# A change to a kernel

A Trainium2 kernel in raw Bass. Each change is traced through the code before it is run; then its result is given, and at the end why.

## The inputs

The reference program's inputs, by name, type and shape:

~~~text
L0_attn_x: float32 [8, 1024, 256]
L0_attn_Wq: float32 [256, 256]
L0_attn_bq: float32 [256]
L0_attn_Wk: float32 [256, 256]
L0_attn_bk: float32 [256]
L0_attn_Wv: float32 [256, 256]
L0_attn_bv: float32 [256]
L0_attn_Wo: float32 [256, 256]
L0_attn_bo: float32 [256]
L0_attn_g1: float32 [256]
L0_attn_b1: float32 [256]
L0_attn_W1: float32 [256, 1024]
L0_attn_c1: float32 [1024]
L0_attn_W2: float32 [1024, 256]
L0_attn_c2: float32 [256]
L0_attn_g2: float32 [256]
L0_attn_b2: float32 [256]
L0_ffn_gate_w: float32 [8, 256]
L0_ffn_expert_w: float32 [8, 256, 256]
~~~

## The kernel

This version passes the check below. Parts that the changes do not touch are left out, as marked.

~~~python
from contextlib import ExitStack
import concourse.bass as bass
from concourse import mybir
from concourse.alu_op_type import AluOpType as ALU
ACT = mybir.ActivationFunctionType
F32 = mybir.dt.float32
F16 = mybir.dt.float16
BF16 = mybir.dt.bfloat16
AX = mybir.AxisListType
P = 128
W = 64
HD = 16
WS = 16.0
KONE = 256.0
NEG = -1.0e30
# ... lines 16 to 21 stand in the diff
        self.sem, self.per, self.credit = sem, per, credit
    def at(self, b, k):
        return b * self.per + (k + self.credit)
def build(nc, x, Wq, bq_c, Wk, bk_c, Wv, bv, Wo, bo, g1_c, b1, W1, c1_c, W2, c2, g2, b2, gateT, expT, b1_c, out):
    NB, S, D = x.shape
    F = W1.shape[1]
    E = gateT.shape[1]
    H = D // HD
    T = S // P
    DC = D // P
    FC = F // P
    HALF = S // 2
    TH = T // 2
    G = H // 4
# ... lines 36 to 47 stand in the diff
            return ctx.enter_context(nc.sbuf_tensor(name, shape, dt))
        def count(name, per, credit=0):
            return Count(ctx.enter_context(nc.semaphore(name)), per, credit)
        ident = sb("ident", [P, P], F32)
        mask = sb("mask", [P, 3, WIN], BF16)
        ones16 = sb("ones16", [P, P], F16)
# ... lines 54 to 58 left out
        ex_h, ex_l = sb("ex_h", [P, DC, E, D], F16), sb("ex_l", [P, DC, E, D], F16)
        dg_h, dg_l = sb("dg_h", [P, DC, P], F16), sb("dg_l", [P, DC, P], F16)
        rowb = sb("rowb", [P, D], F16)
        bqk = sb("bqk", [P, 4], F32)
        cols = sb("cols", [P, 2, DC], F32)
# ... lines 64 to 69 stand in the diff
        xnbo = sb("xnbo", [P, T, D], F32)
        res_r = sb("res_r", [P, T, D], F32)
        tr_h, tr_l = sb("tr_h", [P, DC, S], F16), sb("tr_l", [P, DC, S], F16)
        pool1 = sb("pool1", [P, 2, 4, S], F16)
        pool0 = sb("pool0", [P, 2, 8, HALF], F16)
        pool2 = sb("pool2", [P, 3 * 4 * QW], F32)
        q_s = sb("q_s", [P, H, S + 2 * W], F16)
        k_s = sb("k_s", [P, H // 2, S + 2 * W], F16)
        v_a = sb("v_a", [P, T, H, VW], F32)
        m_sb = sb("m_sb", [P, H, T], F32)
        mT = sb("mT", [4 * T, G, P], F16)
# ... lines 81 to 86 stand in the diff
        mv = sb("mv", [P, 3, T, 2], F32)
# ... lines 88 to 94 stand in the diff
        oT = pool0[:, :, :, :].rearrange("p a c t -> p (a c t)").bitcast(F32).rearrange("p (g t) -> p g t", g=G)
        prob = pool2[:, :].rearrange("p (s h q) -> p s h q", s=3, h=4)
# ... lines 97 to 103 stand in the diff
        SB, TB, OB, MB = bank[0:2], bank[2:4], bank[4:6], bank[6:8]
        QB = TB + MB
        wa_in, wb_in = count("wa_in", 0), count("wb_in", 0)
        prep_hi = count("prep_hi", 0)
        prep = count("prep", 0)
        pprep = count("pprep", 0)
        prep_mm = count("prep_mm", 0)
        x_in = count("x_in", 16)
        bn0, ag0, ve0, rs0, nm0 = (count(n, k) for n, k in (("bn0", T), ("ag0", T), ("ve0", 1), ("rs0", 1), ("nm0", 1)))
        xn_rdy = count("xn_rdy", T)
        xT_ps, xT_h, xT_l = count("xT_ps", 4), count("xT_h", 4), count("xT_l", 4)
# ... lines 115 to 122 stand in the diff
        res_st, res_in, out_st = count("res_st", 16), count("res_in", 16), count("out_st", 16, credit=1)
        S_ps, mx = count("S_ps", 2 * STEPS), count("mx", 2 * STEPS)
        mT_ps, mT_ev, mrow = count("mT_ps", G), count("mT_ev", G), count("mrow", 32 * G)
        mx_st = count("mx_st", 16 * G)
        ST_ps, ex_done, masked, pv = (count(n, k) for n, k in (("ST_ps", 2 * STEPS), ("exp_done", 2 * STEPS), ("masked", 2 * STEPS), ("pv", STEPS)))
# ... lines 128 to 131 left out
        u_ps, gel, g_hi, g_lo = (count(n, 2 * FC) for n in ("u_ps", "gel", "g_hi", "g_lo"))
        f_ps, bn2, ag2, ve2, rs2, f1 = (count(n, T) for n in ("f_ps", "bn2", "ag2", "ve2", "rs2", "f1"))
        f2 = count("f2", T, credit=1)
        passed = ctx.enter_context(nc.semaphore("passed"))
# ... lines 136 to 145 left out
        def _(sp):
# ... lines 147 to 155 left out
            def load_weights_b():
                for dst, src in (
# ... lines 158 to 162 left out
                    (rows[:, 0], c2.partition_broadcast(P)), (rows[:, 1], b1.partition_broadcast(P)),
                ):
                    sp.dma_start(dst, src).then_inc(wb_in.sem, 16)
# ... lines 166 to 171 stand in the diff
                    for half, (src, done) in enumerate(((qk_h, qk_hi), (qk_l, qk_lo))):
                        sp.wait_ge(done.sem, done.at(b, 4 * qk + 4))
                        sp.dma_start(pair_dram[half, 2 * qk:2 * qk + 2].rearrange("o p s -> p o s"),
                                     src[:, 2 * qk:2 * qk + 2, :]).then_inc(pair_st.sem, 16)
                    sp.wait_ge(pair_st.sem, pair_st.at(b, 32 * (qk + 1)))
                    for a in range(2):
                        for slot in range(3):
# ... lines 179 to 181 left out
                            dst = k_s[r:r + HD, :, W:W + S] if qk else q_s[r:r + HD, a:H:2, W:W + S]
                            sp.dma_start(dst, src).then_inc(stack.sem, 16)
                for a in range(2):
# ... lines 185 to 192 stand in the diff
                sp.wait_ge(out_st.sem, out_st.at(b, 0))
                sp.dma_start(res_r[:, :, :], res_dram[b]).then_inc(res_in.sem, 16)
            def max_rows(b, g):
                sp.wait_ge(mT_ev.sem, mT_ev.at(b, g + 1))
                sp.dma_start(max_dram[g].rearrange("h (t c) -> (h t) c", t=T), mT[:, g, :]).then_inc(mx_st.sem, 16)
                sp.wait_ge(mx_st.sem, mx_st.at(b, 16 * (g + 1)))
                for a in range(2):
                    r = W * a + 3 * HD
                    sp.dma_start(q_s[r:r + 1, 4 * g + a:4 * g + 4:2, W:W + S],
                                 max_dram[g:g + 1, a::2, :]).then_inc(mrow.sem, 16)
            def store_out(b):
                sp.wait_ge(f2.sem, f2.at(b, T))
                sp.dma_start(out_v[b], res_r[:, :, :]).then_inc(out_st.sem, 16)
            def turn(b, last):
                max_rows(b, 1)
                if not last:
                    load_x(b + 1)
                load_res(b)
# ... lines 211 to 227 stand in the diff
            turn(NB - 1, True)
            sp.wait_ge(out_st.sem, out_st.at(NB - 1, 16))
        @block.gpsimd
        def _(pool):
            done = 0
            def step(ins):
                nonlocal done
                ins.then_inc(pprep.sem, 1)
                done += 1
                pool.wait_ge(pprep.sem, done)
# ... lines 238 to 245 left out
            step(nc.gpsimd.memset(ident[:, :], 0.0))
            step(nc.gpsimd.memset(neghalf[:, :], -0.5))
            step(nc.gpsimd.affine_select(out=ident[:, :], in_=ident[:, :], compare_op=ALU.not_equal, fill=1.0,
                                         base=0, pattern=[[-1, P]], channel_multiplier=1))
            rstd(0, 0, ve0, rs0)
# ... lines 251 to 256 stand in the diff
            step(nc.gpsimd.memset(mask[:, :, :], 0.0))
            step(nc.gpsimd.memset(ones16[:, :], 1.0))
            step(nc.gpsimd.memset(rowb[:, :], 0.0))
            for r in (3 * HD, W + 3 * HD):
                q = r - HD
                step(nc.gpsimd.affine_select(out=k_s[q:q + 32, :, :], in_=k_s[q:q + 32, :, :], compare_op=ALU.not_equal,
                                             fill=KONE, base=-HD, pattern=[[0, H // 2], [0, S + 2 * W]],
                                             channel_multiplier=1))
            for a in range(2):
                part = mask[W * a:W * a + W, :, :]
                step(nc.gpsimd.affine_select(out=part, in_=part, compare_op=ALU.is_ge, fill=NEG, base=0,
# ... lines 268 to 273 stand in the diff
            def band(b, k):
                pool.wait_ge(ex_done.sem, ex_done.at(b, 2 * k + 2))
                pool.sem_inc(passed, 1)
                p = prob[:, k % 3, :, 0:2 * W]
                nc.gpsimd.affine_select(out=p, in_=p, compare_op=ALU.is_ge, fill=0.0, base=0,
                                        pattern=[[0, 4], [1, 2 * W]], channel_multiplier=-1).then_inc(masked.sem, 1)
                p = prob[:, k % 3, :, 2 * W:QW]
                nc.gpsimd.affine_select(out=p, in_=p, compare_op=ALU.is_ge, fill=0.0, base=0,
                                        pattern=[[0, 4], [-1, 2 * W]], channel_multiplier=1).then_inc(masked.sem, 1)
            def residual(b):
                pool.wait_ge(xn_rdy.sem, xn_rdy.at(b, T))
                nc.gpsimd.tensor_tensor(x_sb[:, :, :], x_sb[:, :, :], xn[:, :, :], ALU.add).then_inc(res_p.sem, 1)
                pool.wait_ge(res_p.sem, res_p.at(b, 1))
                nc.gpsimd.tensor_tensor(x_sb[:, :, :], x_sb[:, :, :], bc[:, 3:4, :].broadcast_to([P, T, D]),
                                        ALU.add).then_inc(res_p.sem, 1)
            def residual_attn(b, first=False):
                if not first:
# ... lines 291 to 296 stand in the diff
                    if k == 19 and not last:
                        rstd(b + 1, 0, ve0, rs0)
                if not last:
                    residual(b + 1)
# ... lines 301 to 306 stand in the diff
            residual(0)
# ... lines 308 to 313 stand in the diff
        @block.vector
        def _(dve):
            done = 0
            def step(ins, wait=False):
                nonlocal done
                ins.then_inc(prep.sem, 1)
                done += 1
                if wait:
                    dve.wait_ge(prep.sem, done)
# ... lines 323 to 344 left out
            def weights_c(t):
                low(w2_h[:, t], w2_l[:, t], SW2[:, t], 4 * DC + 1)
                c, w = t // TH, F // TH
                f = slice(t % TH * w, t % TH * w + w)
                low(w1_h[:, c, f], w1_l[:, c, f], SW1[:, c, f], 4 * DC + 2 + c)
            def weights_d():
                dve.wait_ge(pprep.sem, N_PPREP)
                step(nc.vector.tensor_tensor(rows[:, 0], rows[:, 0], rows[:, 1], ALU.add), wait=True)
                step(nc.vector.tensor_scalar(rowb[0:1, :], rows[0:1, 0], WS, None, ALU.mult))
                step(nc.vector.tensor_scalar(rows[32:33, 1], rows[32:33, 0], WS, None, ALU.mult), wait=True)
                step(nc.vector.tensor_copy(rowb[32:33, :], rows[32:33, 1]), wait=True)
                step(nc.vector.tensor_tensor(rowb[32:33, :], rows[32:33, 1], rowb[32:33, :], ALU.subtract))
                for c in range(DC):
                    step(nc.vector.tensor_scalar(ftmp[:, c, 0:P], ident[:, :], cols[:, 0, c:c + 1], None, ALU.mult), wait=True)
# ... lines 359 to 366 stand in the diff
                dve.wait_ge(x_in.sem, x_in.at(b, 16))
                for t in range(T):
                    bn(b, 0, t, x_sb[:, t, :], bn0, t)
                dve.wait_ge(bn0.sem, bn0.at(b, T))
                dve.sem_inc(passed, 1)
# ... lines 372 to 374 left out
                nc.vector.tensor_scalar(ve[:, 0, :], mv[:, 0, :, 1], EPS, None, ALU.add).then_inc(ve0.sem, 1)
# ... lines 376 to 384 left out
            def c2_stage(b, first=False):
# ... lines 386 to 401 left out
                nc.vector.tensor_reduce(mx8[:, 0, :], sc[:, :, :], AX.X, ALU.max).then_inc(onehot.sem, 1)
                dve.wait_ge(onehot.sem, onehot.at(b, 1))
                nc.vector.tensor_tensor(oh[:, :, :], sc[:, :, :], mx8[:, 0, :].unsqueeze(2).broadcast_to([P, T, E]),
                                        ALU.is_ge).then_inc(onehot.sem, 1)
                dve.wait_ge(onehot.sem, onehot.at(b, 2))
                iota_b = iota8[:, :].unsqueeze(1).broadcast_to([P, T, E])
                nc.vector.tensor_tensor(oh2[:, :, :], oh[:, :, :], iota_b, ALU.mult).then_inc(onehot.sem, 1)
                dve.wait_ge(onehot.sem, onehot.at(b, 3))
                nc.vector.tensor_reduce(mx8[:, 1, :], oh2[:, :, :], AX.X, ALU.min).then_inc(onehot.sem, 1)
                dve.wait_ge(onehot.sem, onehot.at(b, 4))
# ... lines 412 to 433 stand in the diff
                for pu in range(2):
                    u = 2 * j + pu
                    dve.wait_ge(S_ps.sem, S_ps.at(b, u + 1))
                    dve.sem_inc(passed, 1)
                    for i in range(2):
                        h = 4 * g + 2 * pu + i
                        ins = nc.vector.tensor_tensor_reduce(
                            out=SB[u % 2][:, i * WIN:i * WIN + WIN], in0=SB[u % 2][:, i * WIN:i * WIN + WIN], in1=mask[:, v, :], scale=1.0,
                            scalar=-3.0e38, op0=ALU.add, op1=ALU.max, accum_out=m_sb[:, h, t:t + 1])
                    ins.then_inc(mx.sem, 1)
# ... lines 444 to 487 left out
            def f_out(b, t):
# ... lines 489 to 492 left out
                nc.vector.scalar_tensor_tensor(out=res_r[:, t, :], in0=ftmp[:, t % 2, :], scalar=rs[:, 2, t:t + 1],
                                               in1=res_r[:, t, :], op0=ALU.mult, op1=ALU.add).then_inc(f2.sem, 1)
            def gelu_low(b, u):
                hf, c = divmod(u, FC)
                dve.wait_ge(g_hi.sem, g_hi.at(b, u + 1))
                nc.vector.tensor_tensor(gL[hf][:, c, :], g32[:, u % 2, :], gH[hf][:, c, :], ALU.subtract).then_inc(g_lo.sem, 1)
            def d_stage(b, last):
                for u in range(4):
                    hf, c = divmod(u, DC)
# ... lines 502 to 513 stand in the diff
                            max_cols(b + 1, 0)
                        maxima(b + 1, T + t)
                    f_out(b, t)
            def turn(b, last):
# ... lines 518 to 524 left out
                if not last:
                    xn_low(b + 1)
                b_stage(b)
                if last:
# ... lines 529 to 535 stand in the diff
            xn_low(0)
# ... lines 537 to 544 stand in the diff
                maxima(0, j)
            with dve.Fori(0, NB - 1) as b:
                turn(b, False)
            turn(NB - 1, True)
        @block.scalar
        def _(act):
            def high(hi, src):
                nc.scalar.activation(hi, src, ACT.Copy, scale=WS).then_inc(prep_hi.sem, 1)
# ... lines 553 to 559 left out
            def weights_b():
# ... lines 561 to 564 left out
                act.wait_ge(prep.sem, N_PREP_W1)
                for c in range(DC):
                    high(w1_h[:, c], SW1[:, c])
            def norm(b, i, src, dst, rdy, tiles=range(T)):
                for t in tiles:
                    nc.scalar.activation(dst[:, t, :], src[:, t, :], ACT.Identity, bias=nm[:, i, t:t + 1],
                                         scale=rs[:, i, t:t + 1]).then_inc(rdy.sem, 1)
            def xn_tile(b, t, first=False):
                if t == 0:
# ... lines 574 to 580 stand in the diff
                act.wait_ge(xT_ps.sem, xT_ps.at(b, u + 1))
                nc.scalar.activation(tr_h[:, c, hf * HALF:hf * HALF + HALF], MB[u % 2][:, :], ACT.Copy).then_inc(xT_h.sem, 1)
            def c2_stage(b):
                for u in range(8):
                    o, hf = divmod(u, 2)
# ... lines 586 to 592 stand in the diff
                    u = 2 * k + pu
                    act.wait_ge(ST_ps.sem, ST_ps.at(b, u + 1))
                    nc.scalar.activation(prob[:, k % 3, 2 * pu:2 * pu + 2, :], TB[u % 2][:, :].rearrange("p (h q) -> p h q", h=2),
                                         ACT.Exp, scale=EXP_SCALE).then_inc(ex_done.sem, 1)
            def heads_out(b, g, hf):
                act.wait_ge(pv.sem, pv.at(b, T * g + (5 if hf == 0 else T)))
                nc.scalar.activation(oT[:, g, hf * HALF:hf * HALF + HALF], OB[hf][:, :], ACT.Copy).then_inc(oT_ev.sem, 1)
# ... lines 600 to 605 left out
            def turn(b, last):
# ... lines 607 to 629 left out
                for u in range(4):
                    hf, c = divmod(u, DC)
                    act.wait_ge(nT_ps.sem, nT_ps.at(b, u + 1))
                    nc.scalar.activation(tr_h[:, c, hf * HALF:hf * HALF + HALF], MB[u % 2][:, :], ACT.Copy).then_inc(nT_h.sem, 1)
                for u in range(2 * FC):
# ... lines 635 to 637 left out
                    act.wait_ge(u_ps.sem, u_ps.at(b, u + 1))
                    if u >= 2:
                        act.wait_ge(g_lo.sem, g_lo.at(b, u - 1))
# ... lines 641 to 646 stand in the diff
            for u in range(4):
# ... lines 648 to 653 stand in the diff
            turn(NB - 1, True)
        @block.tensor
        def _(pe):
            pe.sem_inc(f2.sem, f2.credit)
            def b1_w1():
                pe.wait_ge(wb_in.sem, 16 * N_WB)
                for f in range(FC):
                    for c in range(DC):
                        mm = nc.tensor.matmul(MB[0][:, f:f + 1], SW1[:, c, f * P:f * P + P], cols[:, 1, c:c + 1],
                                              start=(c == 0), stop=(c == DC - 1))
                mm.then_inc(prep_mm.sem, 1)
            def triple(dst, lh, ll, rh, rl, start, stop):
                n = len(lh)
                for c in range(n):
                    nc.tensor.matmul(dst, lh[c], rh[c], start=start and c == 0, stop=False)
                    nc.tensor.matmul(dst, lh[c], rl[c], start=False, stop=False)
                for c in range(n):
                    mm = nc.tensor.matmul(dst, ll[c], rh[c], start=False, stop=stop and c == n - 1)
                return mm
# ... lines 673 to 684 left out
            def c2_stage(b, first):
                for u in range(8):
# ... lines 687 to 693 left out
                    mm = triple(QB[u % 4][:, :], [wqk_h[:, c, f] for c in range(DC)], [wqk_l[:, c, f] for c in range(DC)],
                                [tr_h[:, c, s] for c in range(DC)], [tr_l[:, c, s] for c in range(DC)], True, True)
                    mm.then_inc(qk_ps.sem, 1)
                for t in range(T):
                    if t >= 2:
                        pe.wait_ge(v_ev.sem, v_ev.at(b, 2 * (t - 1)))
                    elif not first:
                        pe.wait_ge(r1.sem, r1.at(b - 1, T))
                    s = slice(t * P, t * P + P)
# ... lines 703 to 720 stand in the diff
                    pe.wait_ge(stack.sem, stack.at(b, 16 * NSTACK))
                for pu in range(2) if half is None else (half,):
                    u = 2 * j + pu
                    if not first or u >= 2:
                        pe.wait_ge(mx.sem, mx.at(b, u - 1))
                    for i in range(2):
                        h = 4 * g + 2 * pu + i
                        for bl in range(2):
                            w0 = (2 * t + bl) * W
                            mm = nc.tensor.matmul(SB[u % 2][W * bl:W * bl + W, i * WIN:i * WIN + WIN],
                                                  q_s[:, h, W + w0:2 * W + w0], k_s[:, h // 2, w0:w0 + WIN],
                                                  start=True, stop=True)
                    mm.then_inc(S_ps.sem, 1)
            def max_cols(b, g):
                pe.wait_ge(mx.sem, mx.at(b, 2 * T * (g + 1)))
                nc.tensor.transpose(MB[g % 2][0:4 * T, 0:P], m_sb[:, 4 * g:4 * g + 4, :].rearrange("p h t -> p (h t)"),
                                    ident[:, :]).then_inc(mT_ps.sem, 1)
            def scores_t(b, k, pu):
                g, t = divmod(k, T)
                if t == 0 and pu == 0:
                    pe.wait_ge(mrow.sem, mrow.at(b, 32 * (g + 1)))
                u = 2 * k + pu
                if u >= 2:
                    pe.wait_ge(ex_done.sem, ex_done.at(b, u - 1))
                for i in range(2):
                    h = 4 * g + 2 * pu + i
                    mm = nc.tensor.matmul(TB[u % 2][:, i * QW:i * QW + QW], k_s[:, h // 2, W + t * P:W + t * P + P],
                                          q_s[:, h, t * P:t * P + QW], start=True, stop=True)
                mm.then_inc(ST_ps.sem, 1)
# ... lines 750 to 772 left out
            def b_stage(b, last):
                for s in range(T + 4):
# ... lines 775 to 787 left out
                    if 2 <= s < T + 2:
# ... lines 789 to 792 left out
                        for c in range(DC):
                            mm = nc.tensor.transpose(TB[t % 2][:, c * P:c * P + P], attn[:, t % 2, c * P:c * P + P], ident[:, :])
                        mm.then_inc(t2_ps.sem, 1)
                    if s >= 4:
# ... lines 797 to 800 left out
                        for c in range(DC):
                            mm = nc.tensor.matmul(OB[t % 2][:, 0:D], aT[:, t % 2, c, :], wo[:, c, :], start=(c == 0), stop=(c == DC - 1))
                        mm.then_inc(wo_ps.sem, 1)
            def w1_unit(b, u, last):
                hf, f = divmod(u, FC)
                pe.wait_ge(nT_l.sem, nT_l.at(b, DC * hf + DC))
# ... lines 807 to 813 stand in the diff
                            [tr_h[:, c, s] for c in range(DC)], [tr_l[:, c, s] for c in range(DC)], True, True)
                mm.then_inc(u_ps.sem, 1)
            def w2_tile(b, t, last):
                hf = t // TH
                pe.wait_ge(g_lo.sem, g_lo.at(b, FC * (hf + 1)))
# ... lines 819 to 828 left out
                mm = triple(dst, [gH[hf][:, f, s] for f in range(FC)], [gL[hf][:, f, s] for f in range(FC)],
                            [w2_h[:, f] for f in range(FC)], [w2_l[:, f] for f in range(FC)], False, True)
                mm.then_inc(f_ps.sem, 1)
            def d_stage(b, last):
                for u in range(4):
                    pe.wait_ge(n1_rdy.sem, n1_rdy.at(b, TH * (u // DC) + TH))
# ... lines 835 to 848 stand in the diff
                        scores(b + 1, T + t)
            def turn(b, last):
                for k in range(STEPS + LAG):
# ... lines 852 to 858 left out
                    if k >= STEPS and not last:
                        for u in (0, 1):
                            xn_transposes(b + 1, 2 * (k - STEPS) + u)
                    if k >= LAG:
                        values(b, k - LAG)
# ... lines 864 to 870 stand in the diff
                xn_transposes(0, u, first=True)
            pe.wait_ge(prep.sem, N_PREP_A)
            c2_stage(0, True)
# ... lines 874 to 880 stand in the diff
                    max_cols(0, 0)
                scores(0, j, first=True)
            with pe.Fori(0, NB - 1) as b:
# ... lines 884 to 891 stand in the diff
def kernel(**inputs):
    import numpy as _np
# ... lines 894 to 898 left out
    def add(name, a):
# ... lines 900 to 917 left out
~~~

## The check

Each version is built for the chip and then run in the instruction-level simulator with its race detector on. The run must end, and the outputs must be finite and agree with the reference within bounds. A version can fail by a data race, a semaphore race, a deadlock, NaN or inf, wrong values, a read of memory that it has not written, or a refusal by the build. The simulator fills memory that was never written with NaN and refuses most reads of bytes that still belong to an earlier tile.

## Change 1, to the kernel above

~~~diff
--- before.py
+++ after.py
@@ -16,6 +16,7 @@
 EPS = 1e-5
 LEAD = 16
 MAX_AT = 1
+ROUTE_POS = 9
 LAG = 2
 class Count:
     def __init__(self, sem, per, credit=0):
@@ -36,12 +37,16 @@
     STEPS = G * T
     WIN = 3 * W
     QW = 4 * W
+    NT = T + E - 1
+    RUN = 3
     EXP_SCALE = HD ** -0.5 / (WS * WS)
     VW = 32
     x_v = x.rearrange("b (t p) d -> b p t d", p=P)
     out_v = out.rearrange("b (t p) d -> b p t d", p=P)
     res_dram = nc.dram_tensor("res_dram", (NB, P, T, D), F32, kind="Internal").ap()
     pair_dram = nc.dram_tensor("pair_dram", (2, 4, P, S), F16, kind="Internal").ap()
+    xs_dram = nc.dram_tensor("xs_dram", (NT * P, D), F32, kind="Internal").ap()
+    ys_dram = nc.dram_tensor("ys_dram", (NT * P, D), F32, kind="Internal").ap()
     max_dram = nc.dram_tensor("max_dram", (G, 4, S), F16, kind="Internal").ap()
     with ExitStack() as ctx:
         def sb(name, shape, dt):
@@ -64,6 +69,10 @@
         c1c = sb("c1c", [P, FC], F32)
         bc = sb("bc", [P, 4, D], F32)
         iota8 = sb("iota8", [P, E], F32)
+        before = sb("before", [P, P], F16)
+        upto = sb("upto", [P, E, E], F32)
+        full = sb("full", [P, E], F32)
+        tile_no = sb("tile_no", [P, NT], F32)
         neghalf = sb("neghalf", [P, T], F32)
         x_sb = sb("x_sb", [P, T, D], F32)
         xn = sb("xn", [P, T, D], F32)
@@ -81,6 +90,12 @@
         sc = sb("sc", [P, T, E], F32)
         oh = sb("oh", [P, T, E], F32)
         oh2 = sb("oh2", [P, T, E], F32)
+        oh16 = sb("oh16", [P, T + 1, E], F16)
+        cnt = sb("cnt", [P, E, E], F32)
+        tiles = sb("tiles", [P, 3, E], F32)
+        own = sb("own", [P, NT, E - 1], F32)
+        posf, pos = sb("posf", [P, T], F32), sb("pos", [P, T], mybir.dt.uint32)
+        tef, te = sb("tef", [P, NT], F32), sb("te", [P, NT], mybir.dt.uint32)
         mx8 = sb("mx8", [P, 2, T], F32)
         rec = sb("rec", [P, T, H], F32)
         st = sb("st", [P, 3, T, 6], F32)
@@ -88,7 +103,6 @@
         ve = sb("ve", [P, 3, T], F32)
         rs = sb("rs", [P, 3, T], F32)
         nm = sb("nm", [P, 2, T], F32)
-        ftmp = sb("ftmp", [P, 2, D], F32)
         qk_h, qk_l = pool1[:, 0], pool1[:, 1]
         gH = [pool0[:, 0], pool1[:, 0].rearrange("p a (c t) -> p (a c) t", c=2)]
         gL = [pool0[:, 1], pool1[:, 1].rearrange("p a (c t) -> p (a c) t", c=2)]
@@ -97,7 +111,11 @@
         n1 = pool2[:, 0:T * D].rearrange("p (t d) -> p t d", t=T)
         g32 = pool2[:, T * D:T * D + 2 * HALF].rearrange("p (s t) -> p s t", s=2)
         stage = pool2[:, :]
-        rows = stage[:, 1560:1560 + 2 * D].rearrange("p (a d) -> p a d", a=2)
+        ftmp = pool2[:, T * D:T * D + 2 * D].rearrange("p (a d) -> p a d", a=2)
+        rows = pool2[:, (T + 2) * D:(T + 4) * D].rearrange("p (a d) -> p a d", a=2)
+        xs_h, xs_l = (pool2[:, (T + 2 + i) * D:(T + 3 + i) * D].bitcast(F16).rearrange("p (s c q) -> p s c q", s=2, c=DC) for i in range(2))
+        xs = xn[:, 0:2 * RUN, :]
+        ys = xn[:, 2 * RUN:T, :]
         attn = g32[:, 0, :].rearrange("p (s d) -> p s d", s=2)
         aT = g32[:, 1, :].rearrange("p (s c q) -> p s c q", s=2, c=DC)
         bank = [ctx.enter_context(nc.psum_tensor(f"bank{i}", [P, 512], F32)) for i in range(8)]
@@ -115,8 +133,13 @@
         qk_ps, qk_hi, qk_lo = count("qk_ps", 8), count("qk_hi", 8), count("qk_lo", 8)
         v_ps, v_ev = count("v_ps", T), count("v_ev", 2 * T)
         onehot = count("onehot", 6)
+        rank_ps, route = count("rank_ps", 1), count("route", 12)
+        scat, xs_in = count("scat", 16 * T), count("xs_in", 16 * (NT // RUN))
+        xs_ps, xs_hi, xs_lo = count("xs_ps", NT), count("xs_hi", NT), count("xs_lo", NT)
+        y_ps, y_ev, y_st = count("y_ps", NT), count("y_ev", NT), count("y_st", 16 * NT)
+        y_in, res_y = count("y_in", 16 * T), count("res_y", 1, credit=1)
         res_p = count("res_p", 3)
-        ex_ps, ex_ev = count("ex_ps", T * E // 2), count("ex_ev", T * E)
+        xs_fill = count("xs_fill", 0)
         NSTACK = 2 * 2 * 3 + 2
         stack = count("stack", 16 * NSTACK)
         pair_st = count("pair_st", 16 * 4)
@@ -166,6 +189,8 @@
             def load_x(b, first=False):
                 if not first:
                     sp.wait_ge(res_st.sem, res_st.at(b, 0))
+                    sp.sem_inc(passed, 1)
+                    sp.wait_ge(res_y.sem, res_y.at(b - 1, 0))
                 sp.dma_start(x_sb[:, :, :], x_v[b]).then_inc(x_in.sem, 16)
             def stacks(b):
                 for qk in range(2):
@@ -185,8 +210,27 @@
                     r = W * a + 3 * HD
                     sp.dma_start(q_s[r:r + 1, a:H:2, W:W + S], q_s[r:r + 1, 1 - a:H:2, W:W + S]).then_inc(stack.sem, 16)
             def store_res(b):
-                sp.wait_ge(ex_ev.sem, ex_ev.at(b, T * E))
+                sp.wait_ge(res_p.sem, res_p.at(b, 2))
                 sp.dma_start(res_dram[b], x_sb[:, :, :]).then_inc(res_st.sem, 16)
+            def load_sorted(b, g):
+                if g == 0:
+                    sp.wait_ge(scat.sem, scat.at(b, 16 * T))
+                    sp.sem_inc(passed, 1)
+                    sp.wait_ge(res_p.sem, res_p.at(b, 3))
+                if g >= 2:
+                    sp.wait_ge(xs_ps.sem, xs_ps.at(b, RUN * (g - 1)))
+                sp.dma_start(xs[:, g % 2 * RUN:g % 2 * RUN + RUN, :],
+                             xs_dram[g * RUN * P:(g + 1) * RUN * P, :].rearrange("(t p) d -> p t d", p=P)).then_inc(xs_in.sem, 16)
+            def sorted_tiles(b, rows_too):
+                load_sorted(b, 0)
+                load_sorted(b, 1)
+                for i in range(NT):
+                    sp.wait_ge(y_ev.sem, y_ev.at(b, i + 1))
+                    sp.dma_start(ys_dram[i * P:i * P + P, :], ys[:, i % 2, :]).then_inc(y_st.sem, 16)
+                    if i % RUN == RUN - 1 and i // RUN + 2 < NT // RUN:
+                        load_sorted(b, i // RUN + 2)
+                    if i == 5 and rows_too:
+                        max_rows(b, 0)
             def load_res(b):
                 sp.wait_ge(res_st.sem, res_st.at(b, 16))
                 sp.sem_inc(passed, 1)
@@ -211,17 +255,20 @@
                 for g in range(2, G):
                     max_rows(b, g)
                 if not last:
+                    store_res(b + 1)
                     stacks(b + 1)
-                    store_res(b + 1)
-                    max_rows(b + 1, 0)
+                    sorted_tiles(b + 1, True)
                 store_out(b)
             sp.sem_inc(out_st.sem, out_st.credit)
+            sp.sem_inc(res_y.sem, res_y.credit)
             load_x(0, first=True)
             load_weights_a()
             load_weights_b()
+            sp.dma_start(xs_dram, x.rearrange("b s d -> (b s) d")[0:NT * P, :]).then_inc(xs_fill.sem, 16)
             sp.wait_ge(pprep.sem, N_PPREP)
+            store_res(0)
             stacks(0)
-            store_res(0)
+            sorted_tiles(0, False)
             max_rows(0, 0)
             with sp.Fori(0, NB - 1) as b:
                 turn(b, False)
@@ -251,6 +298,7 @@
             step(nc.gpsimd.iota(iota8[:, :], pattern=[[1, E]], base=-E, channel_multiplier=0, allow_small_or_imprecise_dtypes=True))
             step(nc.gpsimd.memset(v_a[:, :, :, :], 0.0))
             step(nc.gpsimd.memset(v_a[:, :, :, HD:HD + 1], 1.0))
+            step(nc.gpsimd.memset(oh16[:, :, :], 0.0))
             assert done == N_PPREP_V
             step(nc.gpsimd.memset(q_s[:, :, :].rearrange("p h s -> p (h s)").bitcast(F32), 0.0))
             step(nc.gpsimd.memset(k_s[:, :, :].rearrange("p h s -> p (h s)").bitcast(F32), 0.0))
@@ -268,6 +316,14 @@
                                              pattern=[[0, 3], [1, WIN]], channel_multiplier=-1))
                 step(nc.gpsimd.affine_select(out=part, in_=part, compare_op=ALU.is_ge, fill=NEG, base=2 * W,
                                              pattern=[[0, 3], [-1, WIN]], channel_multiplier=1))
+            step(nc.gpsimd.memset(before[:, :], 1.0))
+            step(nc.gpsimd.affine_select(out=before[:, :], in_=before[:, :], compare_op=ALU.is_gt, fill=0.0,
+                                         base=0, pattern=[[1, P]], channel_multiplier=-1))
+            step(nc.gpsimd.memset(upto[:, :, :], 1.0))
+            step(nc.gpsimd.affine_select(out=upto[:, :, :], in_=upto[:, :, :], compare_op=ALU.is_ge, fill=0.0,
+                                         base=0, pattern=[[1, E], [-1, E]], channel_multiplier=0))
+            step(nc.gpsimd.iota(full[:, :], pattern=[[P, E]], base=0, channel_multiplier=0, allow_small_or_imprecise_dtypes=True))
+            step(nc.gpsimd.iota(tile_no[:, :], pattern=[[1, NT]], base=0, channel_multiplier=0, allow_small_or_imprecise_dtypes=True))
             step(nc.gpsimd.memset(mask[0:W, 0, 0:W], NEG))
             step(nc.gpsimd.memset(mask[W:P, 2, 2 * W:WIN], NEG))
             assert done == N_PPREP
@@ -291,6 +347,26 @@
                     pool.wait_ge(r1.sem, r1.at(b, 0))
                 nc.gpsimd.tensor_tensor(xnbo[:, :, :], xn[:, :, :], bc[:, 0:1, :].broadcast_to([P, T, D]),
                                         ALU.add).then_inc(res_p.sem, 1)
+            def send(b):
+                for t in range(T):
+                    if t == 0:
+                        pool.wait_ge(route.sem, route.at(b, ROUTE_POS))
+                        pool.sem_inc(passed, 1)
+                    nc.gpsimd.indirect_dma_start(out=xs_dram[:, :], out_offset=bass.IndirectOffsetOnAxis(ap=pos[:, t:t + 1], axis=0),
+                                                 in_=xn[:, t, :], in_offset=None).then_inc(scat.sem, 16)
+            def fetch(b, last):
+                pool.wait_ge(y_st.sem, y_st.at(b, 16 * NT))
+                pool.sem_inc(passed, 1)
+                if not last:
+                    pool.wait_ge(res_st.sem, res_st.at(b + 1, 16))
+                    pool.sem_inc(passed, 1)
+                for t in range(T):
+                    nc.gpsimd.indirect_dma_start(out=x_sb[:, t, :], out_offset=None, in_=ys_dram[:, :],
+                                                 in_offset=bass.IndirectOffsetOnAxis(ap=pos[:, t:t + 1], axis=0)).then_inc(y_in.sem, 16)
+                pool.wait_ge(res_in.sem, res_in.at(b, 16))
+                pool.sem_inc(passed, 1)
+                pool.wait_ge(y_in.sem, y_in.at(b, 16 * T))
+                nc.gpsimd.tensor_tensor(res_r[:, :, :], res_r[:, :, :], x_sb[:, :, :], ALU.add).then_inc(res_y.sem, 1)
             def turn(b, last):
                 for k in range(STEPS):
                     band(b, k)
@@ -301,6 +377,9 @@
                 rstd(b, 1, ve1, rs1)
                 if not last:
                     residual_attn(b + 1)
+                fetch(b, last)
+                if not last:
+                    send(b + 1)
                 for t in range(T):
                     rstd(b, 2, ve2, rs2, t)
             pool.wait_ge(wa_in.sem, 16 * N_WA)
@@ -308,6 +387,8 @@
             pool.wait_ge(wb_in.sem, 16 * N_WB)
             pool.wait_ge(prep.sem, N_PREP_EX)
             residual_attn(0, first=True)
+            pool.wait_ge(xs_fill.sem, 16)
+            send(0)
             with pool.Fori(0, NB - 1) as b:
                 turn(b, False)
             turn(NB - 1, True)
@@ -359,8 +440,7 @@
                     step(nc.vector.tensor_scalar(dg_h[:, c], ftmp[:, c, 0:P], WS, None, ALU.mult), wait=True)
                     step(nc.vector.scalar_tensor_tensor(out=dg_l[:, c], in0=ftmp[:, c, 0:P], scalar=WS, in1=dg_h[:, c],
                                                         op0=ALU.mult, op1=ALU.subtract))
-                assert done == N_PREP, done
-                dve.wait_ge(prep.sem, done)
+                assert done == N_PREP_D, done
             def bn(b, i, t, src, bnc, k):
                 nc.vector.bn_stats(st[:, i, t, :], src).then_inc(bnc.sem, 1)
             def c1_stage(b):
@@ -412,22 +492,48 @@
                 nc.vector.tensor_tensor(oh[:, :, :], iota_b, mx8[:, 1, :].unsqueeze(2).broadcast_to([P, T, E]),
                                         ALU.is_equal).then_inc(onehot.sem, 1)
                 dve.wait_ge(onehot.sem, onehot.at(b, 5))
-                nc.vector.tensor_scalar(oh[:, :, :], oh[:, :, :], 1.0 / WS, None, ALU.mult).then_inc(onehot.sem, 1)
-                dve.wait_ge(onehot.sem, onehot.at(b, 6))
-            def experts(b, first=False):
-                dve.wait_ge(res_p.sem, res_p.at(b, 2))
-                for u in range(T * E // 2):
-                    t, pr = divmod(u, E // 2)
-                    dve.wait_ge(ex_ps.sem, ex_ps.at(b, u + 1))
-                    for j in range(2):
-                        e = 2 * pr + j
-                        if e:
-                            dve.wait_ge(ex_ev.sem, ex_ev.at(b, 2 * u + j))
-                        nc.vector.scalar_tensor_tensor(
-                            out=x_sb[:, t, :], in0=TB[u % 2][:, j * D:j * D + D], scalar=oh[:, t, e:e + 1],
-                            in1=x_sb[:, t, :], op0=ALU.mult, op1=ALU.add).then_inc(ex_ev.sem, 1)
-                    if first and pr == E // 2 - 1:
-                        weights_c(t)
+                nc.vector.tensor_copy(oh16[:, 0:T, :], oh[:, :, :]).then_inc(onehot.sem, 1)
+            def routing(b, first=False):
+                ps = SB[0][:, 0:(T + 1) * E].rearrange("p (t e) -> p t e", e=E)
+                n = 0
+                def then(ins):
+                    nonlocal n
+                    ins.then_inc(route.sem, 1)
+                    n += 1
+                dve.wait_ge(rank_ps.sem, rank_ps.at(b, 1))
+                then(nc.vector.tensor_tensor(cnt[:, :, :], ps[:, T, :].unsqueeze(2).broadcast_to([P, E, E]),
+                                             full[:, :].unsqueeze(1).broadcast_to([P, E, E]), ALU.is_gt))
+                dve.wait_ge(route.sem, route.at(b, n))
+                then(nc.vector.tensor_reduce(tiles[:, 0, :], cnt[:, :, :], AX.X, ALU.add))
+                dve.wait_ge(route.sem, route.at(b, n))
+                then(nc.vector.tensor_tensor(cnt[:, :, :], tiles[:, 0:1, :].broadcast_to([P, E, E]), upto[:, :, :], ALU.mult))
+                dve.wait_ge(route.sem, route.at(b, n))
+                then(nc.vector.tensor_reduce(tiles[:, 1, :], cnt[:, :, :], AX.X, ALU.add))
+                dve.wait_ge(route.sem, route.at(b, n))
+                then(nc.vector.tensor_tensor(tiles[:, 2, :], tiles[:, 1, :], tiles[:, 0, :], ALU.subtract))
+                dve.wait_ge(route.sem, route.at(b, n))
+                then(nc.vector.scalar_tensor_tensor(out=oh2[:, :, :], in0=tiles[:, 2:3, :].broadcast_to([P, T, E]), scalar=float(P),
+                                                    in1=ps[:, 0:T, :], op0=ALU.mult, op1=ALU.add))
+                dve.wait_ge(route.sem, route.at(b, n))
+                then(nc.vector.tensor_tensor(oh2[:, :, :], oh2[:, :, :], oh[:, :, :], ALU.mult))
+                dve.wait_ge(route.sem, route.at(b, n))
+                then(nc.vector.tensor_reduce(posf[:, :], oh2[:, :, :], AX.X, ALU.add))
+                dve.wait_ge(route.sem, route.at(b, n))
+                if not first:
+                    dve.sem_inc(passed, 1)
+                    dve.wait_ge(y_in.sem, y_in.at(b - 1, 16 * T))
+                then(nc.vector.tensor_copy(pos[:, :], posf[:, :]))
+                assert n == ROUTE_POS
+                then(nc.vector.tensor_tensor(own[:, :, :], tiles[:, 1:2, 0:E - 1].broadcast_to([P, NT, E - 1]),
+                                             tile_no[:, :].unsqueeze(2).broadcast_to([P, NT, E - 1]), ALU.is_le))
+                dve.wait_ge(route.sem, route.at(b, n))
+                then(nc.vector.tensor_reduce(tef[:, :], own[:, :, :], AX.X, ALU.add))
+                dve.wait_ge(route.sem, route.at(b, n))
+                then(nc.vector.tensor_copy(te[:, :], tef[:, :]))
+            def xs_low(b, i):
+                dve.wait_ge(xs_hi.sem, xs_hi.at(b, i + 1))
+                nc.vector.tensor_tensor(xs_l[:, i % 2, :, :], TB[i % 2][:, 0:D].rearrange("p (c q) -> p c q", c=DC),
+                                        xs_h[:, i % 2, :, :], ALU.subtract).then_inc(xs_lo.sem, 1)
             def maxima(b, j):
                 g, t = divmod(j, T)
                 v = 0 if t == 0 else 2 if t == T - 1 else 1
@@ -502,12 +608,18 @@
                     dve.wait_ge(nT_h.sem, nT_h.at(b, u + 1))
                     s = slice(hf * HALF, hf * HALF + HALF)
                     nc.vector.tensor_tensor(tr_l[:, c, s], MB[u % 2][:, :], tr_h[:, c, s], ALU.subtract).then_inc(nT_l.sem, 1)
+                if not last:
+                    routing(b + 1)
                 for u in range(2 * FC):
                     gelu_low(b, u)
                     if u % 2 and not last:
                         maxima(b + 1, u // 2)
-                dve.wait_ge(res_in.sem, res_in.at(b, 16))
-                for t in range(T):
+                dve.wait_ge(res_y.sem, res_y.at(b, 1))
+                dve.sem_inc(passed, 1)
+                for t in range(T):
+                    for i in range(2 * t, min(2 * t + 2, NT)):
+                        if not last:
+                            xs_low(b + 1, i)
                     f_stats(b, t)
                     if not last:
                         if t == 1:
@@ -529,7 +641,6 @@
                     nm1_stage(b)
                 else:
                     c2_stage(b + 1)
-                    experts(b + 1)
                 d_stage(b, last)
             c1_stage(0)
             weights_a()
@@ -537,8 +648,15 @@
             dve.wait_ge(pprep.sem, N_PPREP_V)
             c2_stage(0, first=True)
             weights_b()
-            experts(0, first=True)
+            dve.wait_ge(pprep.sem, N_PPREP)
+            routing(0, first=True)
             weights_d()
+            for i in range(NT):
+                xs_low(0, i)
+                if i < T:
+                    weights_c(i)
+            assert done == N_PREP, done
+            dve.wait_ge(prep.sem, done)
             for j in range(LEAD):
                 if j == 10:
                     max_cols(0, 0)
@@ -574,7 +692,7 @@
                     act.wait_ge(nm0.sem, nm0.at(b, 1))
                     act.sem_inc(passed, 1)
                     if not first:
-                        act.wait_ge(res_p.sem, res_p.at(b, 0))
+                        act.wait_ge(y_st.sem, y_st.at(b, 0))
                 norm(b, 0, x_sb, xn, xn_rdy, (t,))
             def xn_high(b, u):
                 hf, c = divmod(u, DC)
@@ -586,7 +704,20 @@
                     act.wait_ge(qk_ps.sem, qk_ps.at(b, u + 1))
                     nc.scalar.activation(qk_h[:, o, hf * HALF:hf * HALF + HALF], QB[u % 4][:, :], ACT.Identity,
                                          bias=bqk[:, o:o + 1]).then_inc(qk_hi.sem, 1)
+            def xs_high(b, i):
+                act.wait_ge(xs_ps.sem, xs_ps.at(b, i + 1))
+                nc.scalar.activation(xs_h[:, i % 2, :, :], TB[i % 2][:, 0:D].rearrange("p (c q) -> p c q", c=DC),
+                                     ACT.Copy).then_inc(xs_hi.sem, 1)
+            def y_out(b, i):
+                act.wait_ge(y_ps.sem, y_ps.at(b, i + 1))
+                act.sem_inc(passed, 1)
+                if i >= 2:
+                    act.wait_ge(y_st.sem, y_st.at(b, 16 * (i - 1)))
+                nc.scalar.activation(ys[:, i % 2, :], TB[i % 2][:, 0:D], ACT.Copy, scale=1.0 / WS).then_inc(y_ev.sem, 1)
             def exps(b, k):
+                if k == 2:
+                    act.wait_ge(f2.sem, f2.at(b, 0))
+                    act.sem_inc(passed, 1)
                 if k >= 3:
                     act.wait_ge(pv.sem, pv.at(b, k - 2))
                 for pu in range(2):
@@ -641,6 +772,14 @@
                     nc.scalar.activation(g32[:, u % 2, :], TB[u % 2][:, :], ACT.Gelu_apprx_tanh, bias=c1c[:, c:c + 1],
                                          scale=1.0 / WS).then_inc(gel.sem, 1)
                 gelu_high(b, 2 * FC - 1)
+                if not last:
+                    act.wait_ge(g_lo.sem, g_lo.at(b, 2 * FC))
+                    act.sem_inc(passed, 1)
+                    for t in range(T):
+                        for i in range(2 * t, min(2 * t + 2, NT)):
+                            xs_high(b + 1, i)
+                        for i in range(2 * t, min(2 * t + 2, NT)):
+                            y_out(b + 1, i)
             weights_a()
             for t in range(T):
                 xn_tile(0, t, first=True)
@@ -648,6 +787,12 @@
                 xn_high(0, u)
             c2_stage(0)
             weights_b()
+            act.wait_ge(prep.sem, N_PREP_D)
+            for t in range(T):
+                for i in range(2 * t, min(2 * t + 2, NT)):
+                    xs_high(0, i)
+                for i in range(2 * t, min(2 * t + 2, NT)):
+                    y_out(0, i)
             act.wait_ge(prep.sem, N_PREP)
             with act.Fori(0, NB - 1) as b:
                 turn(b, False)
@@ -703,18 +848,36 @@
                     mm = triple(OB[t % 2][:, 0:D + E], [tr_h[:, c, s] for c in range(DC)], [tr_l[:, c, s] for c in range(DC)],
                                 [wvg_h[:, c] for c in range(DC)], [wvg_l[:, c] for c in range(DC)], True, True)
                     mm.then_inc(v_ps.sem, 1)
-            def experts(b, first=False):
-                for u in range(T * E // 2):
-                    t, pr = divmod(u, E // 2)
-                    if u < 2:
-                        pe.wait_ge(qk_lo.sem, qk_lo.at(b, 8))
-                    else:
-                        pe.wait_ge(ex_ev.sem, ex_ev.at(b, 2 * (u - 1)))
-                    s = slice(t * P, t * P + P)
-                    e = slice(2 * pr, 2 * pr + 2)
-                    mm = triple(TB[u % 2][:, :], [tr_h[:, c, s] for c in range(DC)], [tr_l[:, c, s] for c in range(DC)],
-                                [ex_h[:, c, e] for c in range(DC)], [ex_l[:, c, e] for c in range(DC)], True, True)
-                    mm.then_inc(ex_ps.sem, 1)
+            def ranks(b, first=False):
+                pe.wait_ge(onehot.sem, onehot.at(b, 6))
+                if not first:
+                    pe.wait_ge(mx.sem, mx.at(b, 0))
+                nc.tensor.matmul(SB[0][:, 0:(T + 1) * E], before[:, :], oh16[:, :, :].rearrange("p t e -> p (t e)"),
+                                 start=True, stop=True)
+                for t in range(T):
+                    mm = nc.tensor.matmul(SB[0][:, (t + 1) * E:(T + 1) * E], ones16[:, :],
+                                          oh16[:, t:t + 1, :].broadcast_to([P, T - t, E]), start=False, stop=True,
+                                          skip_group_check=True)
+                mm.then_inc(rank_ps.sem, 1)
+            def sorted_transposes(b, i):
+                if i % RUN == 0:
+                    pe.wait_ge(xs_in.sem, xs_in.at(b, 16 * (i // RUN + 1)))
+                if i >= 2:
+                    pe.wait_ge(y_ev.sem, y_ev.at(b, i - 1))
+                for c in range(DC):
+                    mm = nc.tensor.transpose(TB[i % 2][:, c * P:c * P + P], xs[:, i % (2 * RUN), c * P:c * P + P], ident[:, :])
+                mm.then_inc(xs_ps.sem, 1)
+            def sorted_expert(b, i):
+                if i == 0:
+                    pe.wait_ge(route.sem, route.at(b, 12))
+                    pe.sem_inc(passed, 1)
+                e = nc.values_load(te[0:1, i:i + 1], engines=[mybir.EngineType.PE], min_val=0, max_val=E - 1,
+                                   skip_runtime_bounds_check_because="it counts how many of E - 1 experts end before the tile")
+                pe.wait_ge(xs_lo.sem, xs_lo.at(b, i + 1))
+                we = [[w[:, c, bass.ds(e, 1), :] for c in range(DC)] for w in (ex_h, ex_l)]
+                mm = triple(TB[i % 2][:, 0:D], [xs_h[:, i % 2, c, :] for c in range(DC)], [xs_l[:, i % 2, c, :] for c in range(DC)],
+                            we[0], we[1], True, True)
+                mm.then_inc(y_ps.sem, 1)
             def scores(b, j, first=False, half=None):
                 g, t = divmod(j, T)
                 if j == 0 and not half:
@@ -807,7 +970,7 @@
                 if u >= 2:
                     pe.wait_ge(gel.sem, gel.at(b, u - 1))
                 elif not last:
-                    pe.wait_ge(ex_ev.sem, ex_ev.at(b + 1, T * E))
+                    pe.wait_ge(qk_lo.sem, qk_lo.at(b + 1, 8))
                 s = slice(hf * HALF, hf * HALF + HALF)
                 fs = slice(f * P, f * P + P)
                 mm = triple(TB[u % 2][:, :], [w1_h[:, c, fs] for c in range(DC)], [w1_l[:, c, fs] for c in range(DC)],
@@ -835,14 +998,24 @@
                     if u >= 2:
                         pe.wait_ge(nT_l.sem, nT_l.at(b, u - 1))
                     elif not last:
-                        pe.wait_ge(xT_l.sem, xT_l.at(b + 1, 4))
+                        pe.wait_ge(qk_lo.sem, qk_lo.at(b + 1, 8))
                     transposes(n1, u, nT_ps)
+                    if u == 1 and not last:
+                        ranks(b + 1)
                 for u in range(2 * FC):
                     w1_unit(b, u, last)
                     if u % 2 and not last:
                         scores(b + 1, u // 2)
                 for t in range(T):
+                    for i in range(2 * t, min(2 * t + 2, NT)):
+                        if not last:
+                            if i == 0:
+                                pe.wait_ge(gel.sem, gel.at(b, 2 * FC))
+                            sorted_transposes(b + 1, i)
                     w2_tile(b, t, last)
+                    for i in range(2 * t, min(2 * t + 2, NT)):
+                        if not last:
+                            sorted_expert(b + 1, i)
                     if not last:
                         if t == 1:
                             max_cols(b + 1, 0)
@@ -864,7 +1037,6 @@
                 b_stage(b, last)
                 if not last:
                     c2_stage(b + 1, False)
-                    experts(b + 1)
                 d_stage(b, last)
             pe.wait_ge(pprep.sem, 3)
             for u in range(4):
@@ -874,7 +1046,13 @@
             pe.wait_ge(qk_lo.sem, qk_lo.at(0, 8))
             b1_w1()
             pe.wait_ge(prep.sem, N_PREP_EX)
-            experts(0)
+            pe.wait_ge(pprep.sem, N_PPREP)
+            ranks(0, first=True)
+            for t in range(T):
+                for i in range(2 * t, min(2 * t + 2, NT)):
+                    sorted_transposes(0, i)
+                for i in range(2 * t, min(2 * t + 2, NT)):
+                    sorted_expert(0, i)
             pe.wait_ge(prep.sem, N_PREP)
             for j in range(LEAD):
                 if j == 10:
@@ -884,8 +1062,8 @@
                 turn(b, False)
             turn(NB - 1, True)
 N_WA, N_WB = 8, 12
-N_PPREP_V, N_PPREP = 6, 19
-N_PREP_A, N_PREP_W1, N_PREP_EX, N_PREP = 7, 10, 12, 39
+N_PPREP_V, N_PPREP = 7, 26
+N_PREP_A, N_PREP_W1, N_PREP_EX, N_PREP_D, N_PREP = 7, 10, 12, 23, 39
 _INS = ["L0_attn_x", "L0_attn_Wq", "L0_attn_bq", "L0_attn_Wk", "L0_attn_bk", "L0_attn_Wv", "L0_attn_bv", "L0_attn_Wo",
         "L0_attn_bo", "L0_attn_g1", "L0_attn_b1", "L0_attn_W1", "L0_attn_c1", "L0_attn_W2", "L0_attn_c2",
         "L0_attn_g2", "L0_attn_b2", "L0_ffn_gate_w", "L0_ffn_expert_w"]
~~~

### Trace

1. Hunks in order.
- Constants ROUTE_POS=9, NT=T+E-1, RUN=3; DRAM xs_dram and ys_dram.
- New SBUF before, upto, full, tile_no, oh16, cnt, tiles, own, posf, pos, tef, te. ftmp moves into pool2, rows moves within it, and xs_h and xs_l are new there; xs and ys alias xn.
- Counts rank_ps, route, scat, xs_in, xs_ps/hi/lo, y_ps/ev/st, y_in, res_y (credit 1), xs_fill. ex_ps and ex_ev go.
- SP: load_x also waits res_y; store_res waits res_p; load_sorted and sorted_tiles are new; turn order changes.
- Pool: seven prep steps, send, fetch.
- DVE: experts removed, routing and xs_low added, weights_c interleaved, res_y wait in d_stage.
- ACT: xs_high, y_out, and waits in xn_tile and exps.
- PE: ranks into SB[0], sorted_transposes and sorted_expert on TB, changed TB and MB gates.
- N_PPREP_V 7, N_PPREP 26, N_PREP_D 23.

2. Shapes. The two-expert slice fills a 512-column bank, so D=256 and DC=2. Four (hf, c) units of 512 columns give S=1024, T=8. The code fits E=8, G=4, STEPS=32, NT=15, FC=8. NT//RUN=5 loads.

3. Prep counts. New Pool steps: oh16 1, before 2, upto 2, full 1, tile_no 1, total 7. 19+7=26 and 6+1=7. On DVE, weights_c runs 8 times with two low calls, so 39-16=23=N_PREP_D. These close.

4. Routing arithmetic. before[k,m]=1 where m-k>0, so the first matmul gives ranks within a tile; its start=True covers columns 0:72. The ones16 matmuls add tile t to columns (t+1)*8:72 on set bits. Column group T holds totals, since oh16[:, T] stays zero. cnt compares total with 128*j, and its sum is ceil(total/128). upto gives an inclusive prefix; tiles[2] the exclusive one. pos = 128*start + rank, below 1920. te counts prefixes <= i, at most 7. The one-hot lost its 1/WS, and y_out has `scale=1.0 / WS`. Each DVE op has at most one PSUM input. Values close.

5. Unwritten rows? Tiles need not be full, but xs_fill copies 1920 rows of x into xs_dram and Pool waits `xs_fill.sem, 16` before send(0). The rows are finite; x has NB*S rows, enough for NB>=2.

6. xn aliases. Does a sorted load overwrite xn while scatters read it? load_sorted(b,0) waits scat 16*8 and res_p 3; the PE transposes of xn precede onehot, hence route and scat. Next batch, xn_tile waits y_st.at(b,0), all earlier stores. Closed.

7. pool2. ftmp is columns 2048:2560, xs_h 2560:2816, xs_l 2816:3072, all inside g32. ACT waits `g_lo.at(b, 2 * FC)` before xs_high; DVE writes ftmp after its own last gelu_low, behind the `bn2` wait in f_stats. Prob slot 2 is 2048:3072, and exps at k==2 waits f2.at(b,0), with y_out already past y_ps. Closed. Where SW1 and SW2 lie is left out; no verdict on that.

8. TB hand-over. sorted_transposes i=0 waits gel 2*FC; i=2 waits y_ev 1; i=14 waits y_ev 13, slot 0 drained. sorted_expert waits xs_lo, which follows xs_hi. The w2_tile destination is left out.

9. Deadlock? SP at i=2 holds y_ev 3 and then waits xs_ps 3: met. At i=5 xs_ps 6: met. At i=5 max_rows(b+1,0) needs mT_ev from the t==1 pass, and y_ev 6 comes from the t=2 pass. fetch(b) needs res_st(b+1), which does not need routing; routing(b+1) waits y_in(b); send(b+1) waits route 9. No cycle.

10. x_sb and res_r. load_x(b+1) waits res_y.at(b,0)=b+1, the credit plus batches 0..b-1. fetch(b) waits res_st.at(b+1,16) before gathering into x_sb. DVE waits res_y.at(b,1) before res_r. ys_dram is rewritten only after scat, issued behind the y_in wait. Closed.

11. DMA counts. SP issues loads 0 and 1 back to back on xs_in, while PE waits xs_in 16 for load 0. Could load 1's partial increments help reach 16? The Trainium skill's DMA page says two DMAs in flight on one semaphore can do that. y_out's `16 * (i - 1)` is similar: store i-1 may be in flight beside store i-2. This is a real weakness; whether the detector separates increments of DMAs from one issuing engine is not shown by the code. It stays possible.

12. SB[0], who reads and who reuses it? ranks(b+1) runs in PE d_stage after the u==1 transposes and writes SB[0][:, 0:72]. Its own guards are onehot.at(b+1,6) and mx.at(b+1,0), so the previous maxima are done. DVE routing(b+1) waits rank_ps and reads `ps[:, T, :]` in instruction 1 and `ps[:, 0:T, :]` in instruction 6, with semaphore round trips between.

13. The next PE writer of SB[0]. After ranks, the loop runs w1_unit u=0, u=1, then scores(b+1,0). Does a wait there cover routing's reads?
- w1_unit 0 and 1 wait nT_l.at(b,2), incremented before routing in DVE order, and qk_lo.at(b+1,8), earlier still. The gel wait starts at u>=2.
- scores(b+1,0) waits `stack.at(b, 16 * NSTACK)`. SP issues stacks(b+1) after store_res(b+1) (res_p 2) and the qk_hi/qk_lo waits; sorted_tiles, the part tied to route, comes afterwards.
- Then `pe.wait_ge(mx.sem, mx.at(b, u - 1))` at u=0 is 64*(b+1)-1, already passed by ranks.
- route is waited on by PE only in sorted_expert i==0, after all 16 w1 units.
So matmuls with out SB[0][W*bl..., i*WIN...] cover columns 0:384, including 0:72, with no edge from route 1 or route 6. The next wait tied to DVE work after routing is mx at u=2, after the write.

14. Could the prologue save it? There PE waits `prep.sem, N_PREP` before scores(0,0), and DVE reaches that after routing(0) and its route waits. Ordered for batch 0 only. With NB>=2, d_stage(0, False) has the unordered pair. The PSUM page also makes a PE write against a DVE read in one bank and quadrant a collision.

15. Weighing. The SB[0] pair (routing(b+1) reading, scores(b+1,0) writing) lacks any ordering path on every schedule; it can also turn ranks into scores and corrupt pos. The shared-count waits of step 11 come earlier in the run but depend on how DMA increments are judged. The forecast is a data race on bank 0, a semaphore race the runner-up.

Verdict before the run: it fails with a data race (chance of passing: 13 in 100).

### Result

The version failed with a semaphore race.

~~~text
SemaphoreRace: PE (I-3985) waits for semaphore $125 xs_in >= 16, which can be met by SP (I-106) (incremented it to 16) and also by SP (I-107) (incremented it to 32): on hardware the wait may pass after either.
~~~

## Trying a fix

Step 11 found it: SP's I-106 and I-107, loads 0 and 1, both feed xs_in, so PE's wait for 16 is ambiguous. Each load, and each y_st store, must wait for its predecessor. Steps 12 to 14's SB[0] race and step 8's missed TB hand-over are closed too.

~~~diff
--- before.py
+++ after.py
@@ -218,4 +218,7 @@
                     sp.sem_inc(passed, 1)
                     sp.wait_ge(res_p.sem, res_p.at(b, 3))
+                if g >= 1:
+                    sp.wait_ge(xs_in.sem, xs_in.at(b, 16 * g))
+                    sp.sem_inc(passed, 1)
                 if g >= 2:
                     sp.wait_ge(xs_ps.sem, xs_ps.at(b, RUN * (g - 1)))
@@ -226,4 +229,7 @@
                 load_sorted(b, 1)
                 for i in range(NT):
+                    if i >= 1:
+                        sp.wait_ge(y_st.sem, y_st.at(b, 16 * i))
+                        sp.sem_inc(passed, 1)
                     sp.wait_ge(y_ev.sem, y_ev.at(b, i + 1))
                     sp.dma_start(ys_dram[i * P:i * P + P, :], ys[:, i % 2, :]).then_inc(y_st.sem, 16)
@@ -882,4 +888,6 @@
                 g, t = divmod(j, T)
                 if j == 0 and not half:
+                    pe.wait_ge(route.sem, route.at(b, 6))
+                    pe.sem_inc(passed, 1)
                     pe.wait_ge(stack.sem, stack.at(b, 16 * NSTACK))
                 for pu in range(2) if half is None else (half,):
@@ -901,4 +909,7 @@
             def scores_t(b, k, pu):
                 g, t = divmod(k, T)
+                if k == 0 and pu == 0:
+                    pe.wait_ge(y_ev.sem, y_ev.at(b, NT))
+                    pe.sem_inc(passed, 1)
                 if t == 0 and pu == 0:
                     pe.wait_ge(mrow.sem, mrow.at(b, 32 * (g + 1)))
~~~

Load g now follows xs_in's first 16 * g increments, and store i follows y_st's first 16 * i, so a later DMA cannot help an earlier count. PE waits route 6 before `scores` reuses SB[0], and y_ev NT before `scores_t` reuses TB, because at i == 5 `max_rows` supplies mrow before the last `y_out`. No cycle appears among the new waits. The left-out places of SW1 and SW2 remain the main risk. Chance of passing: 64 in 100.

The patched version passed the check.

The run passed, so the ambiguous waits are gone; the patched version was not run on a chip. The patch cures xs_in and y_st but adds more order than needed: loads 0 and 1, and successive stores, no longer overlap. "must wait for its predecessor" is false as a need: a semaphore per slot, even and odd, would also do. No run tested the y_st, SB[0] or TB hunks alone.

## Why change 1 failed

An intermediate wait is safe when a later increment is ordered after it or after the increments it counted. The Trainium skill's DMA page gives the hardware reason: engines finish independently, so a second DMA can fill the count early. It reports stale reads observed on trn2, so PE could transpose rows that have not arrived. Before the change, `experts` read `tr_h` and `tr_l`; these DMAs did not exist.

The trace in hindsight. Step 11 found the exact pair and the page's rule, then left it as "It stays possible" because the detector's treatment was "not shown by the code". The hazard itself was settled: load 1 has no guard, the page denies FIFO completion per issuing engine, and the check names a semaphore race as a failure. Step 15 then ranked a bank fault first, although step 14 had shown that the prologue orders that pair for batch 0, where the xs_in wait is already unsafe.

The SB[0] gap of steps 12 and 13 is likely real, but no run reported it. The patched version closes it with `pe.wait_ge(route.sem, route.at(b, 6))`, after routing's last PSUM read.

Step 8 stopped at i=14 and never asked who writes TB next. In the loop, `scores_t(b, 0, 0)` waits for `mrow`, whose rows SP sends at `i == 5`, so it does not cover `y_out` 14 reading TB[0]. That is a likely further race, also unreported, though the lines of PE's `turn` that call `scores_t` are left out; the patched version waits for `y_ev.at(b, NT)`.

To carry over. When a change issues several DMAs on one semaphore, check for each intermediate wait whether every later DMA's increments are ordered after the wait or after the increments that it counts. If they are ordered after neither, treat that as a failure, and compare it with other faults by the first batch in which each occurs.
